# A change to a kernel

A Trainium2 kernel in raw Bass. Each change is traced through the code before it is run; then its result is given, and at the end why.

## The kernel

This version passes the check below. Parts that the changes do not touch are left out, as marked.

~~~python
from contextlib import ExitStack
import concourse.bass as bass
from concourse import mybir
F32 = mybir.dt.float32
F32R = mybir.dt.float32r
U32 = mybir.dt.uint32
ALU = mybir.AluOpType
ACT = mybir.ActivationFunctionType
AX = mybir.AxisListType
P = 128
BANK = 512
LN_EPS = 1e-5
# ... lines 13 to 22 left out
def linear_attention_weights(nc, stack, D, H, F):
    KD = D // P
    w = {}
    for name, cols in (("wq", D), ("wk", D), ("wv", D), ("wo", D), ("rw", H // KD * F)):
        for part in ("hi", "lo"):
            w[f"{name}_{part}"] = stack.enter_context(nc.sbuf_tensor(f"la_{name}_{part}", [P, KD, cols], F32R))
# ... lines 29 to 34 left out
LA_PIECES = ("wq", "wk", "wv", "wo", "rw")
def la_raw(raw, n, w):
    start = sum(w[name + "_hi"].shape[1] * w[name + "_hi"].shape[2] for name in LA_PIECES[:n])
    _, kd, cols = w[LA_PIECES[n] + "_hi"].shape
    return raw[:, start:start + kd * cols].rearrange("p (k n) -> p k n", k=kd)
def load_linear_attention(sp, raw, w, Wq, bq, Wk, bk, Wv, bv, Wo, bo, rw):
    H, DK, F = rw.shape
    KD = Wq.shape[0] // P
    for n, src in enumerate((Wq, Wk, Wv, Wo)):
# ... lines 44 to 54 left out
def zero_linear_attention(nc, raw, w):
    nc.vector.memset(la_raw(raw, 4, w), 0.0).then_inc(w["rw_zeroed"], 1)
    nc.vector.memset(w["bias_rows"][:, :, :].bitcast(F32), 0.0).then_inc(w["rows_zeroed"], 1)
def split_linear_attention_hi(nc, act, raw, w, here):
    act.wait_ge(w["here"], here)
    act.wait_ge(w["rw_zeroed"], 1)
    for n, name in enumerate(LA_PIECES):
        nc.scalar.activation(w[name + "_hi"][:, :, :], la_raw(raw, n, w), ACT.Copy
                             ).then_inc(w["hi_done"], 1)
    act.wait_ge(w["rows_zeroed"], 1)
    for row in (0, 32):
        nc.scalar.activation(w["bias_rows"][row:row + 1, :, :], w["bias_raw"][row:row + 1, :, :], ACT.Copy
                             ).then_inc(w["hi_done"], 1)
def split_linear_attention_lo(nc, dve, raw, w, here):
    dve.wait_ge(w["here"], here)
    for n, name in enumerate(LA_PIECES):
        dve.wait_ge(w["hi_done"], n + 1)
        nc.vector.tensor_tensor(w[name + "_lo"][:, :, :], la_raw(raw, n, w), w[name + "_hi"][:, :, :].bitcast(F32), ALU.subtract
                                ).then_inc(w["lo_done"], 1)
    dve.wait_ge(w["hi_done"], len(LA_PIECES) + 2)
    nc.vector.tensor_tensor(w["bias_rows"][32:33, :, :], w["bias_raw"][32:33, :, :], w["bias_rows"][32:33, :, :].bitcast(F32),
                            ALU.subtract).then_inc(w["lo_done"], 1)
def cross_attention(nc, x, ctx_in, Wq, Wk, Wv, Wo, bo, xres, ident, next_weights, next_inputs):
    NB, NQ, D = x.shape
    _, NC, DC = ctx_in.shape
    INNER = Wq.shape[1]
    DH = 64
    SCALE = DH ** -0.5
    TB = P // NQ
    NT = NB // TB
    UT = 2
    NU = NT // UT
    UTOK = UT * P
# ... lines 88 to 90 left out
    KD = D // P
# ... lines 92 to 95 left out
    with ExitStack() as stack:
        def sb(name, shape, dt=F32):
            return stack.enter_context(nc.sbuf_tensor(name, shape, dt))
        def sem(name):
            return stack.enter_context(nc.semaphore(name))
        raw = sb("xa_raw", [P, 8, BANK])
# ... lines 102 to 137 left out
        score_ps = stack.enter_context(nc.psum_tensor("score_ps", [P, 4, BANK], F32))
        proj_ps = stack.enter_context(nc.psum_tensor("proj_ps", [P, 3, BANK], F32))
        turn_ps = stack.enter_context(nc.psum_tensor("turn_ps", [P, BANK], F32))
        x_here = sem("x_here")
        w_in = sem("w_in")
        ctx_here = [sem("ctx_here0"), sem("ctx_here1")]
        w_hi_done = sem("w_hi_done")
        w_lo_done = sem("w_lo_done")
# ... lines 146 to 182 left out
        NEXT_HERE = 16 * (4 + 2 + 4 + next_inputs[-1].shape[0])
        raw_flat = raw[:, :, :].rearrange("p a n -> p (a n)")
# ... lines 185 to 188 left out
        WEIGHTS = 6
        block = stack.enter_context(nc.Block())
        @block.sync
        def _(sp):
            def load_ctx(t, buf):
                src = ctx_tiles[bass.ds(t, 1), :, :, :].rearrange("a p m d -> p (a m) d")
                sp.dma_start(ctx_nat[buf][:, :, 0:DC], src).then_inc(ctx_here[buf], 16)
                sp.dma_start(ctx_nat[buf][:, :, DC:2 * P], src[:, :, P:DC]).then_inc(ctx_here[buf], 16)
            def load_x(u):
                sp.dma_start(xres[:, bass.ds(UT * u, UT), :], x_tiles[:, bass.ds(UT * u, UT), :]).then_inc(x_here, 16)
            load_x(0)
            load_ctx(0, 0)
            sp.dma_start(raw[:, 0:2, :], Wq.rearrange("(k p) n -> p k n", p=P)).then_inc(w_in, 16)
            for r, w in ((2, Wk), (4, Wv)):
                sp.dma_start(raw[:, r, :], w[0:P, :]).then_inc(w_in, 16)
                for half in range(2):
                    sp.dma_start(raw[half * DR:(half + 1) * DR, r + 1, :], w[P:DC, :]).then_inc(w_in, 16)
            sp.dma_start(raw[:, 6:8, :].rearrange("p a (b n) -> p (a b) n", b=2),
                         Wo.rearrange("(k p) n -> p k n", p=P)).then_inc(w_in, 16)
            for row in (0, 32):
                sp.dma_start(bo_raw[row:row + 1, :], bo.rearrange("(a n) -> a n", a=1)).then_inc(w_in, 16)
            load_ctx(1, 1)
            sp.wait_ge(x_here, 16)
            load_x(1)
            sp.wait_ge(w_hi_done, WEIGHTS)
            sp.wait_ge(w_lo_done, WEIGHTS - 1)
            load_linear_attention(sp, raw_flat, next_weights, *next_inputs)
            def loads(u):
                for a in range(2):
                    sp.wait_ge(ctxT_done, 4 * u + 2 * a - 2)
                    load_ctx(UT * u + a, a)
            with sp.Fori(1, NU - 1) as u:
                loads(u)
                sp.wait_ge(x_here, 16 * u + 16)
                load_x(u + 1)
            loads(NU - 1)
        @block.gpsimd
        def _(pool):
            nc.gpsimd.memset(ident[:, :], 0.0).then_inc(ident_zeroed, 1)
            pool.wait_ge(ident_zeroed, 1)
            nc.gpsimd.affine_select(out=ident[:, :], in_=ident[:, :], compare_op=ALU.not_equal, fill=1.0,
                                    base=0, pattern=[[-1, P]], channel_multiplier=1).then_inc(ident_done, 1)
            pool.wait_ge(ident_done, 1)
            def rstd_of(u):
                pool.wait_ge(var_done, u + 1)
                nc.gpsimd.tensor_tensor(rstd[:, :, :], var_eps[:, :, :], minus_half[:, :, :], ALU.pow
                                        ).then_inc(rstd_done, 1)
            def normalise(t):
                for b in range(TB):
                    pool.wait_ge(inv_done, TB * t + b + 1)
                    nc.gpsimd.tensor_tensor(probs[:, b, :, :], probs[:, b, :, :],
                                            inv_sum[:, b, :].unsqueeze(2).to_broadcast([P, HP, NC]), ALU.mult
                                            ).then_inc(probs_done, 1)
            pool.wait_ge(consts_done, CONSTS)
            rstd_of(0)
            with pool.Fori(0, NU - 1) as u:
                normalise(UT * u)
                rstd_of(u + 1)
                normalise(UT * u + 1)
            for a in range(UT):
                normalise(UT * (NU - 1) + a)
        W_IN = 16 * 10
        weights = [(wq_hi, wq_lo, 0), (wk_hi, wk_lo, 2), (wv_hi, wv_lo, 4)]
# ... lines 252 to 256 left out
        def _(act):
            def ctxT_of(t):
                act.wait_ge(ctx_turned, 2 * t + 1)
                nc.scalar.activation(ctxT_hi[:, :], proj_ps[:, CTX_BANK[0], :], ACT.Copy).then_inc(ctxT_hi_done, 1)
                act.wait_ge(ctx_turned, 2 * t + 2)
                nc.scalar.activation(ctxT_rest[:, :], proj_ps[:, CTX_BANK[1], :], ACT.Copy).then_inc(ctxT_hi_done, 1)
            def kT_of(t, hp):
                act.wait_ge(k_full, HP * t + hp + 1)
                nc.scalar.activation(kT_hi[:, hp, :], proj_ps[:, KEY_BANK[hp], :], ACT.Copy).then_inc(kT_hi_done, 1)
            def v_of(t, buf, m):
                act.wait_ge(v_full, CB * t + m + 1)
                nc.scalar.activation(v_nat[buf][:, m, :], proj_ps[:, VALUE_BANK[m], :], ACT.Copy).then_inc(v_even_done, 1)
# ... lines 269 to 272 left out
            def q_of(u, g):
                act.wait_ge(q_full, 2 * u + g + 1)
                src = turn_ps[:, :].rearrange("p (c i) -> p c i", i=NQ)
                for h in range(2):
                    rows = slice(h * DH, (h + 1) * DH)
                    dst = q_hi[rows, 2 * g:2 * g + 2, :, h * NQ:(h + 1) * NQ].rearrange("p a c i -> p (a c) i")
                    nc.scalar.activation(dst, src[rows], ACT.Copy, scale=SCALE).then_inc(q_hi_done, 1)
# ... lines 280 to 284 left out
            def probsT_of(t, g):
                act.wait_ge(pt_full, 4 * t + g + 1)
                nc.scalar.activation(probsT[:, g, :], turn_ps[:, :], ACT.Copy).then_inc(pt_even_done, 1)
            def oT_of(t):
                for b in range(TB):
                    act.wait_ge(o_full, TB * t + b + 1)
                    for h in range(2):
                        rows = slice(h * DH, (h + 1) * DH)
                        src = score_ps[rows, b, :].rearrange("p (a n) -> p a n", n=P)[:, :, h * NQ:(h + 1) * NQ]
                        nc.scalar.activation(oT_hi[rows, :, b * NQ:(b + 1) * NQ], src, ACT.Copy).then_inc(oT_hi_done, 1)
            act.wait_ge(w_in, W_IN)
            for hi, lo, src in weight_views():
                nc.scalar.activation(hi, src, ACT.Copy).then_inc(w_hi_done, 1)
            act.wait_ge(consts_done, CONSTS)
            act.wait_ge(rows_zeroed, 2)
            for row in (0, 32):
                nc.scalar.activation(bo_rows[row:row + 1, :], bo_raw[row:row + 1, :], ACT.Copy).then_inc(w_hi_done, 1)
# ... lines 302 to 311 left out
            def tile(u, a, last):
# ... lines 313 to 340 left out
                if more:
                    v_of(t + 1, nxt, 2)
                probsT_of(t, 2)
# ... lines 344 to 353 stand in the diff
        def _(dve):
            def moments_of(u):
                for a in range(UT):
                    dve.wait_ge(x_here, 16 * u + 16)
                    nc.vector.bn_stats(stats[:, a, :], slot(xres, UT * u + a)).then_inc(stats_done, 1)
# ... lines 359 to 363 left out
            def xn_of(u):
                dve.wait_ge(rstd_done, u + 1)
                for a in range(UT):
                    nc.vector.tensor_scalar(xn[:, a:a + 1, :], slot(xres, UT * u + a), moments[:, a, 0:1], rstd[:, a, :],
                                            ALU.subtract, ALU.mult).then_inc(xn_done, 1)
            def ctxT_of(t):
                dve.wait_ge(ctxT_hi_done, 2 * t + 1)
                nc.vector.tensor_tensor(ctxT_lo[:, :], proj_ps[:, CTX_BANK[0], :], ctxT_hi[:, :].bitcast(F32), ALU.subtract
                                        ).then_inc(ctxT_done, 1)
                dve.wait_ge(ctxT_hi_done, 2 * t + 2)
                nc.vector.tensor_tensor(ctxT_rest[DR:P, :], proj_ps[DR:P, CTX_BANK[1], :], ctxT_rest[DR:P, :].bitcast(F32),
                                        ALU.subtract).then_inc(ctxT_done, 1)
            def kT_of(t, hp):
                dve.wait_ge(kT_hi_done, HP * t + hp + 1)
                nc.vector.tensor_tensor(kT_lo[:, hp, :], proj_ps[:, KEY_BANK[hp], :], kT_hi[:, hp, :].bitcast(F32),
                                        ALU.subtract).then_inc(kT_done, 1)
# ... lines 380 to 387 left out
            def q_of(u, g):
                src = turn_ps[:, :].rearrange("p (c i) -> p c i", i=NQ)
                for h in range(2):
                    rows = slice(h * DH, (h + 1) * DH)
                    part = [q[rows, 2 * g:2 * g + 2, :, h * NQ:(h + 1) * NQ].rearrange("p a c i -> p (a c) i")
                            for q in (q_hi, q_lo)]
                    dve.wait_ge(q_hi_done, 4 * u + 2 * g + h + 1)
                    nc.vector.scalar_tensor_tensor(out=part[1], in0=src[rows], scalar=SCALE, in1=part[0].bitcast(F32),
                                                   op0=ALU.mult, op1=ALU.subtract).then_inc(q_done, 1)
# ... lines 397 to 407 left out
            def oT_of(t):
                for b in range(TB):
                    for h in range(2):
                        rows = slice(h * DH, (h + 1) * DH)
                        cols = slice(b * NQ, (b + 1) * NQ)
                        src = score_ps[rows, b, :].rearrange("p (a n) -> p a n", n=P)[:, :, h * NQ:(h + 1) * NQ]
                        dve.wait_ge(oT_hi_done, 2 * TB * t + 2 * b + h + 1)
                        nc.vector.tensor_tensor(oT_lo[rows, :, cols], src, oT_hi[rows, :, cols].bitcast(F32),
                                                ALU.subtract).then_inc(oT_done, 1)
            def x_of(t):
                dve.wait_ge(out_full, t + 1)
                dst = slot(xres, t)
                nc.vector.tensor_tensor(dst, turn_ps[:, 0:D].unsqueeze(1), dst, ALU.add).then_inc(x_done, 1)
            nc.vector.memset(minus_half[:, :, :], -0.5).then_inc(consts_done, 1)
            for rows in (ones_rows, bo_rows):
                nc.vector.memset(rows[:, :].bitcast(F32), 0.0).then_inc(rows_zeroed, 1)
# ... lines 424 to 430 left out
            dve.wait_ge(w_in, W_IN)
            for n, (hi, lo, src) in enumerate(weight_views()):
                dve.wait_ge(w_hi_done, n + 1)
                nc.vector.tensor_tensor(lo, src, hi.bitcast(F32), ALU.subtract).then_inc(w_lo_done, 1)
            dve.wait_ge(w_hi_done, WEIGHTS)
            nc.vector.tensor_tensor(bo_rows[32:33, :], bo_raw[32:33, :], bo_rows[32:33, :].bitcast(F32), ALU.subtract
                                    ).then_inc(w_lo_done, 1)
# ... lines 438 to 482 left out
                if not last and a == 0:
                    xn_of(u + 1)
                oT_of(t)
# ... lines 486 to 495 stand in the diff
        @block.tensor
        def _(pe):
            def products(out, pairs):
                for n, (w, m) in enumerate(pairs):
                    ins = nc.tensor.matmul(out, w, m, start=n == 0, stop=n == len(pairs) - 1)
                return ins
            def turn_ctx(u, buf):
# ... lines 503 to 505 left out
                for m in range(CB):
                    ins = nc.tensor.transpose(proj_ps[:, CTX_BANK[0], m * P:(m + 1) * P], ctx_nat[buf][:, m, 0:P], ident[:, :])
                ins.then_inc(ctx_turned, 1)
                for m in range(CB):
                    ins = nc.tensor.transpose(proj_ps[:, CTX_BANK[1], m * P:(m + 1) * P], ctx_nat[buf][:, m, P:2 * P], ident[:, :])
                ins.then_inc(ctx_turned, 1)
            def context_pairs(hi, lo, moving_context, cols):
# ... lines 513 to 599 left out
            pe.wait_ge(w_lo_done, WEIGHTS - 1)
# ... lines 601 to 639 left out
            with pe.Fori(1, NU - 1) as u:
                tile(u, 0, False)
                tile(u, 1, False)
# ... lines 643 to 649 stand in the diff
    UTOK = UT * P
    TB = 2
    ROWS = P // TB
    KD = D // P
    HP = H // 2
    GP = HP // KD
    DV = DK + 1
    PAIR = TB * 2 * DV
    assert GP * P == BANK and 2 * F == P and KD * UTOK == BANK
    with ExitStack() as stack:
        def sb(name, shape, dt=F32):
            return stack.enter_context(nc.sbuf_tensor("la_" + name, shape, dt))
        def sem(name):
            return stack.enter_context(nc.semaphore("la_" + name))
        split = {n: (weights[n + "_hi"], weights[n + "_lo"]) for n in ("wq", "wk", "wv", "wo")}
        rw_hi, rw_lo = weights["rw_hi"], weights["rw_lo"]
        bias_cols, bias_rows = weights["bias_cols"], weights["bias_rows"]
# ... lines 667 to 687 left out
        turn_ps = stack.enter_context(nc.psum_tensor("la_turn_ps", [P, BANK], F32))
        q_ps = stack.enter_context(nc.psum_tensor("la_q_ps", [P, BANK], F32))
        k_ps = stack.enter_context(nc.psum_tensor("la_k_ps", [P, BANK], F32))
        feat_ps = stack.enter_context(nc.psum_tensor("la_feat_ps", [P, 2, BANK], F32))
        sum_ps = stack.enter_context(nc.psum_tensor("la_sum_ps", [P, 2, BANK], F32))
        ends_ps = stack.enter_context(nc.psum_tensor("la_ends_ps", [P, BANK], F32))
# ... lines 694 to 718 left out
        oT_done = sem("oT_done")
        out_full = sem("out_full")
        x_done = sem("x_done")
# ... lines 722 to 727 stand in the diff
                pool.wait_ge(var_done, u + 1)
                nc.gpsimd.tensor_tensor(rstd[:, :, :], var_eps[:, :, :], minus_half[:, :, :], ALU.pow
                                        ).then_inc(rstd_done, 1)
            pool.wait_ge(exponent_done, 1)
            rstd_of(0)
            pool.wait_ge(rstd_done, 1)
            fills = [(ones_rows[:, :].bitcast(F32), 0.0),
                     (v_ones[:, :, :, :, :, :].rearrange("p a c b h d -> p (a c b h d)"), 0.0),
                     (kv[:, :, :, :, :, :].rearrange("p a c b h d -> p (a c b h d)"), 0.0)]
            fills += [(ones_rows[row:row + 1, :].bitcast(F32), 1.0) for row in (0, 32)]
            fills += [(v_ones[b * ROWS:(b + 1) * ROWS, a, :, b, :, DK:DV], 1.0) for a in range(UT) for b in range(TB)]
            for n, (dst, value) in enumerate(fills):
# ... lines 740 to 746 stand in the diff
            def xnT_of(u):
                act.wait_ge(xn_turned, u + 1)
                nc.scalar.activation(xnT_hi[:, :, :].rearrange("p k n -> p (k n)"), turn_ps[:, :], ACT.Copy
                                     ).then_inc(xnT_hi_done, 1)
            def qk_of(u, i):
                act.wait_ge(qk_full[i], u + 1)
                for k in range(KD):
                    src = (q_ps, k_ps)[i][:, k * UTOK:(k + 1) * UTOK]
                    nc.scalar.activation(qk_hi[i][:, k, :], src, ACT.Identity, bias=bias_cols[:, i, k:k + 1]
                                         ).then_inc(qk_hi_done[i], 1)
            def v_of(u):
                act.wait_ge(v_full, u + 1)
                for a in range(UT):
                    for b in range(TB):
                        rows = slice(b * ROWS, (b + 1) * ROWS)
                        src = ends_ps[rows, a * D:(a + 1) * D].rearrange("p (c h d) -> p c h d", h=2, d=DK)
                        nc.scalar.activation(v_ones[rows, a, :, b, :, 0:DK], src, ACT.Copy).then_inc(v_done, 1)
            def kv_of(t, a):
                act.wait_ge(kv_full, t + 1)
                for h in range(2):
                    rows = slice(h * F, (h + 1) * F)
                    src = sum_ps[rows, :, 0:GP * PAIR].rearrange("p g (c n) -> p g c n", n=2 * DV)[:, :, :, h * DV:(h + 1) * DV]
                    dst = kv[rows, a, :, :, h, :].rearrange("p (g c) b d -> p g (c b) d", g=2)
                    nc.scalar.activation(dst, src, ACT.Copy).then_inc(kv_done, 1)
            def oT_of(t, a):
                act.wait_ge(o_turned, t + 1)
                nc.scalar.activation(oT_hi[:, a, :, :].rearrange("p k n -> p (k n)"), (turn_ps, q_ps)[a][:, 0:D],
                                     ACT.Copy).then_inc(oT_hi_done, 1)
# ... lines 775 to 779 left out
            def unit(u, first, last):
                if not first:
                    oT_of(UT * u - 1, 1)
                kv_of(UT * u, 0)
                if not last:
                    xnT_of(u + 1)
                kv_of(UT * u + 1, 1)
                if not last:
                    qk_of(u + 1, 0)
                    qk_of(u + 1, 1)
                oT_of(UT * u, 0)
# ... lines 791 to 797 stand in the diff
        @block.vector
        def _(dve):
            def moments_of(u):
                for a in range(UT):
                    nc.vector.bn_stats(stats[:, a, :], slot(xres, UT * u + a)).then_inc(stats_done, 1)
# ... lines 803 to 807 left out
            def xn_of(u):
                dve.wait_ge(rstd_done, u + 1)
                for a in range(UT):
                    nc.vector.tensor_scalar(xn[:, a:a + 1, :], slot(xres, UT * u + a), moments[:, a, 0:1], rstd[:, a, :],
                                            ALU.subtract, ALU.mult).then_inc(xn_done, 1)
# ... lines 813 to 817 left out
            def qk_of(u, i):
                dve.wait_ge(qk_hi_done[i], KD * u + KD)
                for k in range(KD):
                    nc.vector.scalar_tensor_tensor(out=qk_lo[i][:, k, :], in0=(q_ps, k_ps)[i][:, k * UTOK:(k + 1) * UTOK],
                                                   scalar=bias_cols[:, i, k:k + 1], in1=qk_hi[i][:, k, :].bitcast(F32),
                                                   op0=ALU.add, op1=ALU.subtract).then_inc(qk_done[i], 1)
# ... lines 824 to 831 left out
            def divide(t, a):
                dve.wait_ge(num_full, t + 1)
                for b in range(TB):
                    rows = slice(b * ROWS, (b + 1) * ROWS)
                    src = sum_ps[rows, :, 0:GP * PAIR].rearrange("p g (c b h d) -> p g c b h d", b=TB, h=2, d=DV)
                    nc.vector.tensor_scalar(den[rows, a, :].rearrange("p (g c h) -> p g c h", g=2, h=2),
                                            src[:, :, :, b, :, DK], PHI_EPS, None, ALU.add).then_inc(den_done, 1)
# ... lines 839 to 841 left out
                for b in range(TB):
                    rows = slice(b * ROWS, (b + 1) * ROWS)
                    for g in range(2):
                        src = sum_ps[rows, g, 0:GP * PAIR].rearrange("p (c b h d) -> p c b h d", b=TB, h=2, d=DV)
# ... lines 846 to 865 left out
            def unit(u, first, last):
                k_feat_of(u, 0)
                if not first:
                    oT_of(UT * u - 1, 1)
                k_feat_of(u, 1)
                if not last:
                    moments_of(u + 1)
                    xn_of(u + 1)
                q_feat_of(u, 0)
                q_feat_of(u, 1)
                if not first:
                    x_of(u - 1)
                if not last:
                    xnT_of(u + 1)
                q_feat_of(u, 2)
                q_feat_of(u, 3)
                if not last:
                    qk_of(u + 1, 0)
                divide(UT * u, 0)
                if not last:
                    qk_of(u + 1, 1)
# ... lines 887 to 893 stand in the diff
            x_of(NU - 1)
        @block.tensor
        def _(pe):
            def products(out, pairs):
                for n, (w, m) in enumerate(pairs):
# ... lines 899 to 902 left out
            def turn_xn(u):
                pe.wait_ge(xn_done, UT * u + UT)
                after(pe, oT_done, UT * (u - 1))
                for k in range(KD):
                    for a in range(UT):
                        c = k * UTOK + a * P
                        ins = nc.tensor.transpose(turn_ps[:, c:c + P], xn[:, a, k * P:(k + 1) * P], ident[:, :])
# ... lines 910 to 997 left out
            pe.wait_ge(weights["lo_done"], len(LA_PIECES) + 1)
# ... lines 999 to 1002 left out
            def unit(u, first, last):
                V_DONE = UT * TB * (u + 1)
                k_features(u, 0)
                if not first:
                    project_out(u - 1, 0, V_DONE)
                    turn_o(u - 1, 1, KD * u + KD)
                k_features(u, 1)
                sum_kv(u, 0)
                if not first:
                    project_out(u - 1, 1, V_DONE)
                q_features(u, 0)
                q_features(u, 1)
                if not last:
                    turn_xn(u + 1)
                sum_kv(u, 1)
                q_features(u, 2)
                q_features(u, 3)
                if not last:
                    project_qk(u + 1, 0)
                numerators(u, 0)
                if not last:
                    project_qk(u + 1, 1)
                    project_v(u + 1)
                turn_o(u, 0)
                numerators(u, 1)
            unit(0, True, False)
            with pe.Fori(1, NU - 1) as u:
                unit(u, False, False)
            unit(NU - 1, False, True)
# ... lines 1032 to 1047 stand in the diff
    with ExitStack() as stack:
        def sb(name, shape, dt=F32):
# ... lines 1050 to 1067 stand in the diff
        moments = sb("moments", [P, UT, 2])
        var_eps = sb("var_eps", [P, UT, 1])
        rstd = sb("rstd", [P, UT, 1])
        minus_half = sb("minus_half", [P, UT, 1])
        xn = sb("xn", [P, UT, D])
# ... lines 1073 to 1088 left out
        gatesT = sb("gatesT", [P, UTOK], F32R)
        h = [sb(f"h{i}", [P, KH, UTOK]) for i in range(2)]
        h_hi = [sb(f"h_hi{i}", [P, KH, UTOK], F32R) for i in range(2)]
        h_lo = [sb(f"h_lo{i}", [P, KH, UTOK], F32R) for i in range(2)]
# ... lines 1093 to 1104 stand in the diff
        rstd_done = sem("rstd_done")
        xn_done = sem("xn_done")
        xn_turned = sem("xn_turned")
        xnT_hi_done = sem("xnT_hi_done")
# ... lines 1109 to 1115 left out
        h_full = sem("h_full")
        gelu_done = sem("gelu_done")
        h_hi_done = sem("h_hi_done")
        h_done = sem("h_done")
# ... lines 1120 to 1141 stand in the diff
            sp.wait_ge(stored, 16 * NU)
        @block.gpsimd
        def _(pool):
            nc.gpsimd.iota(expert_ids[:, :, :], pattern=[[0, UT], [1, E]], base=0, channel_multiplier=0,
                           allow_small_or_imprecise_dtypes=True).then_inc(ids_done, 1)
            pool.wait_ge(ids_done, 1)
            pool.wait_ge(consts_done, CONSTS)
            with pool.Fori(0, NU) as u:
# ... lines 1150 to 1160 stand in the diff
                for k in range(KD):
                    act.wait_ge(xn_turned, KD * u + k + 1)
                    nc.scalar.activation(xnT_hi[:, k, :], aux_ps[:, k, :], ACT.Copy).then_inc(xnT_hi_done, 1)
            def exps_of(u):
                act.wait_ge(shifted_done, u + 1)
                nc.scalar.activation(exps[:, :, :], shifted[:, :, :], ACT.Exp).then_inc(exps_done, 1)
            def gatesT_of(u):
                act.wait_ge(gates_turned, u + 1)
                nc.scalar.activation(gatesT[:, :], aux_ps[:, 1, :], ACT.Copy).then_inc(gatesT_done, 1)
            def hidden_of(u, e):
                i = e % 2
                for m in range(KH):
                    act.wait_ge(h_full, KH * (E * u + e) + m + 1)
                    nc.scalar.activation(h[i][:, m, :], h_ps[:, 2 * i + m, :], ACT.Gelu_apprx_tanh,
                                         bias=b_in_cols[:, e, m:m + 1]).then_inc(gelu_done, 1)
# ... lines 1176 to 1186 stand in the diff
                hidden_of(u, 0)
                hidden_of(u, 1)
                gatesT_of(u)
                for e in range(2, E):
                    hidden_of(u, e)
                if not last:
                    xnT_of(u + 1)
                    exps_of(u + 1)
            with act.Fori(0, NU - 1) as u:
                unit(u, False)
            unit(NU - 1, True)
        @block.vector
        def _(dve):
            def moments_of(u):
                for a in range(UT):
                    nc.vector.bn_stats(stats[:, a, :], slot(xres, UT * u + a)).then_inc(stats_done, 1)
# ... lines 1203 to 1207 left out
            def xn_of(u):
                dve.wait_ge(rstd_done, u + 1)
                for a in range(UT):
                    nc.vector.tensor_scalar(xn[:, a:a + 1, :], slot(xres, UT * u + a), moments[:, a, 0:1], rstd[:, a, :],
                                            ALU.subtract, ALU.mult).then_inc(xn_done, 1)
# ... lines 1213 to 1258 left out
            def hidden_of(u, e):
                i = e % 2
                for m in range(KH):
                    dve.wait_ge(h_hi_done, KH * (E * u + e) + m + 1)
                    nc.vector.tensor_tensor(h_lo[i][:, m, :], h[i][:, m, :], h_hi[i][:, m, :].bitcast(F32), ALU.subtract
                                            ).then_inc(h_done, 1)
            def add_expert(u, use, e):
                for j in range(2):
                    dve.wait_ge(y_full, 2 * (USES * u + use) + j + 1)
                    after(dve, y_done, 2 * USES * u + max(2 * use + j - 1, 0))
                    for i in range(2):
                        a = 2 * j + i
                        dst = slot(xres, UT * u + a)
                        ins = nc.vector.scalar_tensor_tensor(out=dst, in0=y_ps[:, j, i * D:(i + 1) * D].unsqueeze(1),
# ... lines 1273 to 1275 left out
            def add_biases(u, use):
                for j in range(2):
                    dve.wait_ge(y_full, 2 * (USES * u + use) + j + 1)
                    dve.wait_ge(y_done, 2 * USES * u + max(2 * use + j - 1, 0))
                    dst = xres[:, bass.ds(UT * u + 2 * j, 2), :]
# ... lines 1281 to 1303 stand in the diff
                hidden_of(u, 1)
                add_expert(u, 0, 0)
                add_biases(u, 1)
                for e in range(2, E):
                    hidden_of(u, e)
                    add_expert(u, e, e - 1)
                    if not last and e == 3:
                        moments_of(u + 1)
                    if not last and e == 4:
                        xn_of(u + 1)
                if not last:
                    xnT_of(u + 1)
                add_expert(u, E, E - 1)
                if not last:
                    shift_of(u + 1)
                    gates_of(u + 1)
            unit(0, False)
# ... lines 1321 to 1324 left out
        def _(pe):
# ... lines 1326 to 1363 left out
            def outputs(u, use, e):
                i = e % 2
                pe.wait_ge(h_done, KH * (E * u + e) + KH)
                for j in range(2):
                    after(pe, y_done, 2 * USES * u + max(2 * use + j - 1, 0))
                    for n in range(2):
                        tok = slice((2 * j + n) * P, (2 * j + n + 1) * P)
                        ins = products(y_ps[:, j, n * D:(n + 1) * D],
                                       [pair for k in range(KH) for pair in
                                        three(h_hi[i][:, k, tok], h_lo[i][:, k, tok], wout_hi[:, e, k, :], wout_lo[:, e, k, :])])
                    ins.then_inc(y_full, 1)
            def biases(u, use):
                pe.wait_ge(gatesT_done, u + 1)
                for j in range(2):
                    pe.wait_ge(y_done, 2 * USES * u + max(2 * use + j - 1, 0))
                    for n in range(2):
                        tok = slice((2 * j + n) * P, (2 * j + n + 1) * P)
                        ins = nc.tensor.matmul(y_ps[:, j, n * D:(n + 1) * D], gatesT[:, tok], b_out_rows[:, :],
                                               start=True, stop=True)
# ... lines 1383 to 1389 stand in the diff
                hidden(u, 1)
                outputs(u, 0, 0)
                turn_gates(u)
                hidden(u, 2)
                biases(u, 1)
                outputs(u, 2, 1)
                for e in range(3, E):
                    hidden(u, e)
                    outputs(u, e, e - 1)
                if not last:
                    turn_xn(u + 1, 0)
                    turn_xn(u + 1, 1)
                outputs(u, E, E - 1)
                if not last:
                    logits(u + 1)
            unit(0, False)
            with pe.Fori(1, NU - 1) as u:
                unit(u, False)
            unit(NU - 1, True)
def perceiver_block(nc, x, ctx, xattn, attn, ffn, out):
    NT = x.shape[0] * x.shape[1] // P
    with ExitStack() as stack:
        xres = stack.enter_context(nc.sbuf_tensor("xres", [P, NT, x.shape[2]], F32))
        ident = stack.enter_context(nc.sbuf_tensor("ident", [P, P], F32))
# ... lines 1414 to 1421 stand in the diff
_FFN = ["L0_ffn_router_w", "L0_ffn_w_in", "L0_ffn_b_in", "L0_ffn_w_out", "L0_ffn_b_out"]
def kernel(**inputs):
    import numpy as _np
# ... lines 1425 to 1428 left out
    for name in ["x", "ctx_768"] + _XATTN + _ATTN + _FFN:
        a = _np.ascontiguousarray(inputs[name])
        arrays[f"in_{name}"] = a
        aps[name] = nc.dram_tensor(f"in_{name}", a.shape, mybir.dt.from_np(a.dtype), kind="ExternalInput").ap()
    out = nc.dram_tensor("out", inputs["x"].shape, F32, kind="ExternalOutput").ap()
# ... lines 1434 to 1436 left out
~~~

## The check

Each version is built for the chip and then run in the instruction-level simulator with its race detector on. The run must end, and the outputs must be finite and agree with the reference within bounds. A version can fail by a data race, a semaphore race, a deadlock, NaN or inf, wrong values, a read of memory that it has not written, or a refusal by the build. The simulator fills memory that was never written with NaN and refuses most reads of bytes that still belong to an earlier tile.

## Change 1, to the kernel above

~~~diff
--- before.py
+++ after.py
@@ -344,10 +344,10 @@
                 oT_of(t)
             tile(0, 0, False)
             tile(0, 1, False)
-            split_linear_attention_hi(nc, act, raw_flat, next_weights, NEXT_HERE)
             with act.Fori(1, NU - 1) as u:
                 tile(u, 0, False)
                 tile(u, 1, False)
+            split_linear_attention_hi(nc, act, raw_flat, next_weights, NEXT_HERE)
             tile(NU - 1, 0, True)
             tile(NU - 1, 1, True)
         @block.vector
@@ -486,10 +486,10 @@
             tile(0, 0, False)
             zero_linear_attention(nc, raw_flat, next_weights)
             tile(0, 1, False)
-            split_linear_attention_lo(nc, dve, raw_flat, next_weights, NEXT_HERE)
             with dve.Fori(1, NU - 1) as u:
                 tile(u, 0, False)
                 tile(u, 1, False)
+            split_linear_attention_lo(nc, dve, raw_flat, next_weights, NEXT_HERE)
             tile(NU - 1, 0, True)
             tile(NU - 1, 1, True)
             x_of(NT - 1)
@@ -643,7 +643,62 @@
             tile(NU - 1, 0, True)
             tile(NU - 1, 1, True)
             project_out(NT - 1)
-def linear_attention(nc, weights, D, H, DK, F, xres, ident):
+MOE_LANE = 32
+def mixture_weights(nc, stack, E, D, H):
+    KD, KH = D // P, H // P
+    w = {}
+    def sb(name, shape, dt=F32):
+        w[name] = stack.enter_context(nc.sbuf_tensor("moe_" + name, shape, dt))
+    sb("raw_in", [P, E, KD, H])
+    sb("raw_out", [P, E, KH, D])
+    for part in ("hi", "lo"):
+        sb("win_" + part, [P, E, KD, H], F32R)
+        sb("wout_" + part, [P, E, KH, D], F32R)
+        sb("router_" + part, [P, KD, E], F32R)
+    sb("raw_router", [P, KD, E])
+    sb("b_in_cols", [P, E, KH])
+    sb("b_out_raw", [P, D])
+    sb("b_out_rows", [P, D], F32R)
+    for name in ("here", "zeroed", "hi_done", "lo_done", "small_hi_done", "small_lo_done"):
+        w[name] = stack.enter_context(nc.semaphore("moe_w_" + name))
+    w["HERE"] = 16 * (3 * E + KD + 3)
+    return w
+def load_mixture(sp, w, router_w, w_in, b_in, w_out, b_out):
+    E, KD = w_in.shape[0], w_in.shape[1] // P
+    for e in range(E):
+        sp.dma_start(w["raw_in"][:, e, :, :], w_in[e].rearrange("(k p) n -> p k n", p=P)).then_inc(w["here"], 16)
+        sp.dma_start(w["raw_out"][:, e, :, :], w_out[e].rearrange("(k p) n -> p k n", p=P)).then_inc(w["here"], 16)
+        sp.dma_start(w["b_in_cols"][:, e, :], b_in[e].rearrange("(k p) -> p k", p=P),
+                     allow_slow_non_contiguous=True).then_inc(w["here"], 16)
+    for k in range(KD):
+        sp.dma_start(w["raw_router"][:, k, :], router_w[k * P:(k + 1) * P, :]).then_inc(w["here"], 16)
+    sp.wait_ge(w["zeroed"], 1)
+    for n in range(3):
+        sp.dma_start(w["b_out_raw"][n * MOE_LANE:n * MOE_LANE + E, :], b_out).then_inc(w["here"], 16)
+def split_expert_hi(nc, act, w, e):
+    act.wait_ge(w["here"], w["HERE"])
+    for part, raw in (("win_hi", "raw_in"), ("wout_hi", "raw_out")):
+        nc.scalar.activation(w[part][:, bass.ds(e, 1), :, :].rearrange("p e k n -> p (e k n)"),
+                             w[raw][:, bass.ds(e, 1), :, :].rearrange("p e k n -> p (e k n)"), ACT.Copy
+                             ).then_inc(w["hi_done"], 1)
+def split_expert_lo(nc, pool, w, e):
+    for n, (hi, lo, raw) in enumerate((("win_hi", "win_lo", "raw_in"), ("wout_hi", "wout_lo", "raw_out"))):
+        pool.wait_ge(w["hi_done"], 2 * e + n + 1)
+        views = [w[name][:, bass.ds(e, 1), :, :].rearrange("p e k n -> p (e k n)") for name in (lo, raw, hi)]
+        nc.gpsimd.tensor_tensor(views[0], views[1], views[2].bitcast(F32), ALU.subtract).then_inc(w["lo_done"], 1)
+def split_small_hi(nc, act, w):
+    act.wait_ge(w["here"], w["HERE"])
+    nc.scalar.activation(w["router_hi"][:, :, :], w["raw_router"][:, :, :], ACT.Copy).then_inc(w["small_hi_done"], 1)
+    act.wait_ge(w["zeroed"], 1)
+    nc.scalar.activation(w["b_out_rows"][:, :], w["b_out_raw"][:, :], ACT.Copy).then_inc(w["small_hi_done"], 1)
+def split_small_lo(nc, dve, w):
+    dve.wait_ge(w["small_hi_done"], 2)
+    nc.vector.tensor_tensor(w["router_lo"][:, :, :], w["raw_router"][:, :, :], w["router_hi"][:, :, :].bitcast(F32),
+                            ALU.subtract).then_inc(w["small_lo_done"], 1)
+    rows = slice(2 * MOE_LANE, 3 * MOE_LANE)
+    nc.vector.tensor_tensor(w["b_out_rows"][rows, :], w["b_out_raw"][rows, :], w["b_out_rows"][rows, :].bitcast(F32),
+                            ALU.subtract).then_inc(w["small_lo_done"], 1)
+def linear_attention(nc, weights, D, H, DK, F, xres, ident, next_weights, next_inputs):
     NT = xres.shape[1]
     UT = 2
     NU = NT // UT
@@ -722,6 +777,11 @@
         CONSTS = 3 + 2 + UT * TB
         FEATS = 2 * UT + HP // 2
         block = stack.enter_context(nc.Block())
+        E = next_inputs[1].shape[0]
+        assert E + 1 < NU - 1
+        @block.sync
+        def _(sp):
+            load_mixture(sp, next_weights, *next_inputs)
         @block.gpsimd
         def _(pool):
             def rstd_of(u):
@@ -740,7 +800,11 @@
                 after(pool, consts_done, n)
                 nc.gpsimd.memset(dst, value).then_inc(consts_done, 1)
             pool.wait_ge(consts_done, CONSTS)
-            with pool.Fori(1, NU) as u:
+            with pool.Fori(1, E + 1) as u:
+                rstd_of(u)
+                split_expert_lo(nc, pool, next_weights, u - 1)
+            pool.wait_ge(next_weights["lo_done"], 2 * E)
+            with pool.Fori(E + 1, NU) as u:
                 rstd_of(u)
         @block.scalar
         def _(act):
@@ -791,7 +855,11 @@
                 if not last:
                     v_of(u + 1)
             unit(0, True, False)
-            with act.Fori(1, NU - 1) as u:
+            with act.Fori(1, E + 1) as u:
+                unit(u, False, False)
+                split_expert_hi(nc, act, next_weights, u - 1)
+            split_small_hi(nc, act, next_weights)
+            with act.Fori(E + 1, NU - 1) as u:
                 unit(u, False, False)
             unit(NU - 1, False, True)
             oT_of(UT * NU - 1, 1)
@@ -887,7 +955,11 @@
                 oT_of(UT * u, 0)
                 divide(UT * u + 1, 1)
             unit(0, True, False)
-            with dve.Fori(1, NU - 1) as u:
+            nc.vector.memset(next_weights["b_out_raw"][:, :], 0.0).then_inc(next_weights["zeroed"], 1)
+            with dve.Fori(1, E + 1) as u:
+                unit(u, False, False)
+            split_small_lo(nc, dve, next_weights)
+            with dve.Fori(E + 1, NU - 1) as u:
                 unit(u, False, False)
             unit(NU - 1, False, True)
             oT_of(UT * NU - 1, 1)
@@ -1032,16 +1104,16 @@
             project_out(NU - 1, 0, UT * TB * NU)
             turn_o(NU - 1, 1, KD * NU)
             project_out(NU - 1, 1, UT * TB * NU)
-def mixture(nc, router_w, w_in, b_in, w_out, b_out, xres, ident, out):
-    E, D, H = w_in.shape
+def mixture(nc, weights, xres, ident, out):
+    _, E, KD, H = weights["raw_in"].shape
+    D = KD * P
     TOP = 2
     NT = xres.shape[1]
     UT = 4
     NU = NT // UT
     UTOK = UT * P
-    KD = D // P
     KH = H // P
-    LANE = 32
+    LANE = MOE_LANE
     USES = E + 1
     assert UTOK == BANK and 2 * D == BANK and TOP == 2
     out_tiles = out.rearrange("(t b) q d -> (b q) t d", b=P // out.shape[1])
@@ -1050,18 +1122,9 @@
             return stack.enter_context(nc.sbuf_tensor("moe_" + name, shape, dt))
         def sem(name):
             return stack.enter_context(nc.semaphore("moe_" + name))
-        raw_in = sb("raw_in", [P, E, KD, H])
-        raw_out = sb("raw_out", [P, E, KH, D])
-        win_hi = sb("win_hi", [P, E, KD, H], F32R)
-        win_lo = sb("win_lo", [P, E, KD, H], F32R)
-        wout_hi = sb("wout_hi", [P, E, KH, D], F32R)
-        wout_lo = sb("wout_lo", [P, E, KH, D], F32R)
-        raw_router = sb("raw_router", [P, KD, E])
-        router_hi = sb("router_hi", [P, KD, E], F32R)
-        router_lo = sb("router_lo", [P, KD, E], F32R)
-        b_in_cols = sb("b_in_cols", [P, E, KH])
-        b_out_raw = sb("b_out_raw", [P, D])
-        b_out_rows = sb("b_out_rows", [P, D], F32R)
+        win_hi, win_lo, wout_hi, wout_lo = (weights[n] for n in ("win_hi", "win_lo", "wout_hi", "wout_lo"))
+        router_hi, router_lo = weights["router_hi"], weights["router_lo"]
+        b_in_cols, b_out_rows = weights["b_in_cols"], weights["b_out_rows"]
         expert_ids = sb("expert_ids", [P, UT, E])
         scratch = sb("scratch", [P, 1])
         stats = sb("stats", [P, UT, 6])
@@ -1093,12 +1156,9 @@
         h_ps = stack.enter_context(nc.psum_tensor("moe_h_ps", [P, 4, BANK], F32))
         y_ps = stack.enter_context(nc.psum_tensor("moe_y_ps", [P, 2, BANK], F32))
         aux_ps = stack.enter_context(nc.psum_tensor("moe_aux_ps", [P, 2, BANK], F32))
-        w_here = sem("w_here")
         zeroed = sem("zeroed")
         ids_done = sem("ids_done")
         consts_done = sem("consts_done")
-        w_hi_done = sem("w_hi_done")
-        w_lo_done = sem("w_lo_done")
         stats_done = sem("stats_done")
         moments_done = sem("moments_done")
         var_done = sem("var_done")
@@ -1120,22 +1180,11 @@
         y_full = sem("y_full")
         y_done = sem("y_done")
         stored = sem("stored")
-        W_HERE = 16 * (2 * E + KD + E + 3)
         CONSTS = 1
         ROUTE = 5 + 2 * UT + 7
         block = stack.enter_context(nc.Block())
         @block.sync
         def _(sp):
-            for e in range(E):
-                sp.dma_start(raw_in[:, e, :, :], w_in[e].rearrange("(k p) n -> p k n", p=P)).then_inc(w_here, 16)
-                sp.dma_start(raw_out[:, e, :, :], w_out[e].rearrange("(k p) n -> p k n", p=P)).then_inc(w_here, 16)
-                sp.dma_start(b_in_cols[:, e, :], b_in[e].rearrange("(k p) -> p k", p=P),
-                             allow_slow_non_contiguous=True).then_inc(w_here, 16)
-            for k in range(KD):
-                sp.dma_start(raw_router[:, k, :], router_w[k * P:(k + 1) * P, :]).then_inc(w_here, 16)
-            sp.wait_ge(zeroed, 3)
-            for n in range(3):
-                sp.dma_start(b_out_raw[n * LANE:n * LANE + E, :], b_out).then_inc(w_here, 16)
             with sp.Fori(0, NU) as u:
                 sp.wait_ge(y_done, 2 * USES * u + 2 * USES)
                 sp.dma_start(out_tiles[:, bass.ds(UT * u, UT), :], xres[:, bass.ds(UT * u, UT), :]).then_inc(stored, 16)
@@ -1150,11 +1199,6 @@
                 pool.wait_ge(var_done, u + 1)
                 nc.gpsimd.tensor_tensor(rstd[:, :, :], var_eps[:, :, :], minus_half[:, :, :], ALU.pow
                                         ).then_inc(rstd_done, 1)
-        pieces = [(router_hi[:, :, :], router_lo[:, :, :], raw_router[:, :, :])]
-        for e in range(E):
-            pieces.append((win_hi[:, e, :, :], win_lo[:, e, :, :], raw_in[:, e, :, :]))
-            pieces.append((wout_hi[:, e, :, :], wout_lo[:, e, :, :], raw_out[:, e, :, :]))
-        WEIGHTS = len(pieces) + 1
         @block.scalar
         def _(act):
             def xnT_of(u):
@@ -1176,11 +1220,6 @@
                 for m in range(KH):
                     act.wait_ge(gelu_done, KH * (E * u + e) + m + 1)
                     nc.scalar.activation(h_hi[i][:, m, :], h[i][:, m, :], ACT.Copy).then_inc(h_hi_done, 1)
-            act.wait_ge(w_here, W_HERE)
-            for hi, lo, src in pieces:
-                nc.scalar.activation(hi, src, ACT.Copy).then_inc(w_hi_done, 1)
-            act.wait_ge(zeroed, 3)
-            nc.scalar.activation(b_out_rows[:, :], b_out_raw[:, :], ACT.Copy).then_inc(w_hi_done, 1)
             xnT_of(0)
             exps_of(0)
             def unit(u, last):
@@ -1281,23 +1320,13 @@
                     nc.vector.tensor_tensor(dst, y_ps[:, j, :].rearrange("p (i n) -> p i n", i=2), dst, ALU.add
                                             ).then_inc(y_done, 1)
             nc.vector.memset(minus_half[:, :, :], -0.5).then_inc(consts_done, 1)
-            nc.vector.memset(b_out_raw[:, :], 0.0).then_inc(zeroed, 1)
-            nc.vector.memset(b_out_rows[:, :].bitcast(F32), 0.0).then_inc(zeroed, 1)
             nc.vector.memset(gate_parts[:, :, :], 0.0).then_inc(zeroed, 1)
             moments_of(0)
             xn_of(0)
-            dve.wait_ge(w_here, W_HERE)
-            for n, (hi, lo, src) in enumerate(pieces):
-                dve.wait_ge(w_hi_done, n + 1)
-                nc.vector.tensor_tensor(lo, src, hi.bitcast(F32), ALU.subtract).then_inc(w_lo_done, 1)
-            dve.wait_ge(w_hi_done, WEIGHTS)
-            rows = slice(2 * LANE, 3 * LANE)
-            nc.vector.tensor_tensor(b_out_rows[rows, :], b_out_raw[rows, :], b_out_rows[rows, :].bitcast(F32), ALU.subtract
-                                    ).then_inc(w_lo_done, 1)
             xnT_of(0)
             shift_of(0)
             dve.wait_ge(ids_done, 1)
-            dve.wait_ge(zeroed, 3)
+            dve.wait_ge(zeroed, 1)
             gates_of(0)
             def unit(u, last):
                 hidden_of(u, 0)
@@ -1383,7 +1412,8 @@
                     ins.then_inc(y_full, 1)
             turn_xn(0, 0)
             turn_xn(0, 1)
-            pe.wait_ge(w_lo_done, WEIGHTS)
+            pe.wait_ge(weights["small_lo_done"], 2)
+            pe.wait_ge(weights["lo_done"], 2 * E)
             logits(0)
             def unit(u, last):
                 hidden(u, 0)
@@ -1414,8 +1444,9 @@
         H, DK, F = attn[-1].shape
         weights = linear_attention_weights(nc, stack, x.shape[2], H, F)
         cross_attention(nc, x, ctx, *xattn, xres, ident, weights, attn)
-        linear_attention(nc, weights, x.shape[2], H, DK, F, xres, ident)
-        mixture(nc, *ffn, xres, ident, out)
+        expert_weights = mixture_weights(nc, stack, *ffn[1].shape)
+        linear_attention(nc, weights, x.shape[2], H, DK, F, xres, ident, expert_weights, ffn)
+        mixture(nc, expert_weights, xres, ident, out)
 _XATTN = ["L0_xattn_Wq", "L0_xattn_Wk", "L0_xattn_Wv", "L0_xattn_Wo", "L0_xattn_bo"]
 _ATTN = ["L0_attn_Wq", "L0_attn_bq", "L0_attn_Wk", "L0_attn_bk", "L0_attn_Wv", "L0_attn_bv", "L0_attn_Wo", "L0_attn_bo",
          "L0_attn_rw"]
~~~

### Trace

**Step 1. Hunks in order.**
- Cross attention, ACT and DVE: `split_linear_attention_hi` and `_lo` move from before the middle `Fori` to after it. Touches `raw_flat`, `la_*_hi/lo`, `bias_rows`, `here`, `hi_done`, `lo_done`.
- New helpers: `mixture_weights` (buffers `moe_raw_in` to `moe_b_out_rows`, six semaphores `moe_w_*`), `load_mixture`, `split_expert_hi/lo`, `split_small_hi/lo`.
- `linear_attention` gains two arguments and a `block.sync` body that runs `load_mixture`.
- Its Pool loop is cut at `E + 1`; the first part adds `split_expert_lo(…, u - 1)` after `rstd_of(u)`, followed by a wait on `lo_done`.
- Its ACT loop is cut at `E + 1`; the first part adds `split_expert_hi(…, u - 1)` after `unit(u)`, then `split_small_hi`.
- Its DVE body gains the `b_out_raw` memset and `split_small_lo`; the loop is cut likewise.
- `mixture` loses its weight buffers, DMAs, splits and three semaphores; `zeroed` is now waited at 1; PE waits on `small_lo_done` 2 and `lo_done` 2E.
- `perceiver_block` calls `mixture_weights` between the two attention stages.

**Step 2. Moved splits in cross attention.** Could the move make a cycle? The ACT split waits on `here` at NEXT_HERE and on `rw_zeroed`. `zero_linear_attention` still runs on DVE between `tile(0, 0)` and `tile(0, 1)`, earlier than either wait. The loads are issued by SP before its own loop. The DVE split waits on `hi_done` 1 to 5 and 7, which ACT raises after its loop, at a point matching DVE's. Between the ACT loop end and its split, nothing needs `la_*_lo`; its printed reader is PE in the next stage, behind `pe.wait_ge(weights["lo_done"], len(LA_PIECES) + 1)`. The move holds on what is printed.

**Step 3. Names and counts of the new loads.** Do the names clash? `mixture` drops `raw_in` and the other eleven buffers that `mixture_weights` creates under the same `moe_` prefix, and drops `w_here`, `w_hi_done`, `w_lo_done`. The remaining `moe_zeroed` differs from `moe_w_zeroed`. The count `HERE = 16 * (3 * E + KD + 3)` matches 3 DMAs per expert, KD router DMAs and 3 bias DMAs. Only the full total is awaited, so partial DMA counts cannot mislead a wait. The bias DMAs wait for `zeroed` 1, raised by the DVE memset of `b_out_raw` after `unit(0)`, so the memset and the DMAs are ordered.

**Step 4. The Pool loop, first trip.** The lines are:
`rstd_of(u)`: `pool.wait_ge(var_done, u + 1)` and one `then_inc(rstd_done, 1)`;
`split_expert_lo(nc, pool, next_weights, u - 1)`: `pool.wait_ge(w["hi_done"], 2 * e + n + 1)`.
Before the loop, `rstd_of(0)` brings `rstd_done` to 1. At u=1, `var_done` must reach 2; DVE's `unit(0)` runs `moments_of(1)`, so this opens, and `rstd_done` becomes 2. Then, with e=0 and n=0, Pool waits for `hi_done` 1. Who raises it, and what must come first? The only increment of that semaphore is in `split_expert_hi`, on ACT.

**Step 5. The ACT side.** ACT's loop at u=1 runs `unit(1, False, False)` and only afterwards `split_expert_hi(…, 0)`. Inside `unit(1)`, after `oT_of(1, 1)` and `kv_of(2, 0)`, comes `xnT_of(u + 1)`, that is `xnT_of(2)`, with `act.wait_ge(xn_turned, u + 1)` at value 3. So `hi_done` stays 0 until the third turn of `xn` is finished.

**Step 6. The turn needs `xn_of(2)`.** PE's `unit(1)` calls `turn_xn(2)`, which begins `pe.wait_ge(xn_done, UT * u + UT)`, value 6. Each `xn_of` adds UT=2: `xn_of(0)` and `xn_of(1)` give 4, so `xn_of(2)` is required. DVE calls it in `unit(1)` as `xn_of(u + 1)`, beginning `dve.wait_ge(rstd_done, u + 1)`, value 3.

**Step 7. Who gives the third `rstd_done`?** The increments so far are `rstd_of(0)` and `rstd_of(1)`: total 2. The third is `rstd_of(2)`, the first statement of Pool's trip u=2. Pool cannot reach it: it is held in trip u=1 on `hi_done` 1. The Trainium skill says GpSimd's queue is strict FIFO, so the later `rstd` instruction cannot pass the held subtraction.

The ring is: Pool waits for `hi_done` 1; ACT must pass `xn_turned` 3 first; PE must pass `xn_done` 6 first; DVE must pass `rstd_done` 3 first; that is Pool's next trip.

**Step 8. Can slack open the ring?** Could an increment already be ahead? In the old code, `pool.Fori(1, NU)` ran `rstd_of(u)` freely, so trip 2 followed `var_done` 3 with nothing from ACT between. Now two ACT-dependent waits stand there. `var_done` 3 comes from `moments_of(2)` in DVE `unit(1)`, which precedes `xn_of(2)`; that value may well arrive, but Pool is not there to use it. The `rstd` buffer is single and no printed line of this stage writes it apart from `rstd_of`. Could the turn be satisfied otherwise? `xn_turned` at value 3 needs u=2 by the wait's own formula; the increment line in `turn_xn` lies in the part left out, but each turn is gated by `xn_done` 6 for `u=2`, and `xnT_of(0)` and `xnT_of(1)` use values 1 and 2. An increment of one per turn is what those waits require. No schedule or timing breaks the cycle, for every edge is a fixed program-order or semaphore edge.

**Step 9. Remaining places.** `split_small_lo`: DVE waits `small_hi_done` 2, raised by ACT after its first loop; DVE needs nothing later from itself for that in the printed lines beyond its completed `unit(E)`, so this edge alone looks sound. The mixture reads `b_in_cols` on ACT, which waited for HERE in the split; PE is gated by both low-part semaphores.

The Pool subtraction takes three SBUF operands with fp32-size elements and no PSUM, legal for that engine by the memory rules. Whether a register-indexed slice accepts `.bitcast(F32)` is the builder's matter; nothing printed refuses it. `b_out_rows` loses its zeroing, but the whole buffer is written by the ACT copy from a fully zeroed `b_out_raw`, so no unwritten bytes remain there.

The SBUF total cannot be formed, since several allocations and the input shapes are left out; the weight buffers now live through the linear attention, which leaves some doubt about space.

**Step 10. Weighing.** The ring of steps 4 to 7 holds on every schedule and is met in the first trip of the split loop. A build refusal for space or a view rule would come earlier but has no printed support. The forecast is that all four compute engines stop in unit 1 of the linear attention and the run ends as a deadlock.

Verdict before the run: it deadlocks (chance of passing: 3 in 100).

### Result

The version deadlocked.

~~~text
DeadlockException: Deadlock detected!
simulate(): machine quiescent with 8 timeline(s) still parked — deadlock:
  Core 0: PE waits for DVE, DVE waits for PL, PL waits for ACT, ACT waits for PE.
  The program has branches, so an instruction said to be still to come may never run.
  Core 0: PE is stuck at I-3062 (EventSemaphore, just before kernel.py:981): la_xn_done (Sem160) is 4 and must be >= 6. DVE I-2515 (TensorScalarPtr, kernel.py:879) would add 1, but DVE is stuck at it; 3 more instructions would add to it.
  Core 0: DVE is stuck at I-2515 (TensorScalarPtr, kernel.py:879): la_rstd_done (Sem159) is 2 and must be >= 3. PL I-2188 (TensorTensor, kernel.py:789) adds 1 on each pass of its loop, and PL is stuck in that loop at I-5674; 1 more instruction would add to it.
  Core 0: PL is stuck at I-5674 (FusedRegOps, just before kernel.py:688): moe_w_hi_done (Sem150) is 0 and must be >= 1. ACT I-2315 (Activation, kernel.py:681) would add 1, but comes 14 instructions after I-2285, where ACT is stuck; 1 more instruction would add to it.
  Core 0: ACT is stuck at I-2285 (Activation, kernel.py:813): la_xn_turned (Sem161) is 2 and must be >= 3. PE I-3066 (Matmult, kernel.py:981) would add 1, but comes 4 instructions after I-3062, where PE is stuck.
  Core 0: SP is stuck at I-3321 (EventSemaphore, just after kernel.py:677): barrier_Pool_Activation_PE_DVE_SP_release (Sem97) is 0 and must be >= 1. PL I-3
~~~

## Trying a fix

Steps 4 to 7 found this ring. In the message PE lacks la_xn_done 6, DVE lacks la_rstd_done 3, PL lacks moe_w_hi_done 1 and ACT lacks la_xn_turned 3. The repair must raise hi_done before ACT's unit(u); Pool's work stays unchanged.

~~~diff
--- before.py
+++ after.py
@@ -857,6 +857,6 @@
             unit(0, True, False)
             with act.Fori(1, E + 1) as u:
+                split_expert_hi(nc, act, next_weights, u - 1)
                 unit(u, False, False)
-                split_expert_hi(nc, act, next_weights, u - 1)
             split_small_hi(nc, act, next_weights)
             with act.Fori(E + 1, NU - 1) as u:
~~~

ACT raises both counts for expert u - 1 before unit(u), so Pool can subtract and reach rstd_of(u + 1). The copy needs only the loads, whose memset follows DVE's unit(0); that unit needs rstd_of(1), which Pool issues before its split. No count or buffer size changes. The remaining risk is a fault in the later small splits or the mixture stage, which the deadlock hid; the printed waits there look sufficient. Chance of passing: 88 in 100.

The patched version passed the check.

The run confirms the forecast: the ring is gone, and no second fault showed in the small splits or the mixture; the patched version was not run on a chip. The patch cures the fault and keeps the whole change. It gives up an overlap: ACT waits for all expert loads before `unit(1)`, not after it. The try's "must raise hi_done before ACT's unit(u)" is too strict: with Pool's work unchanged, `hi_done` need only be raised ahead of `xnT_of(u + 1)`. Calling `split_expert_hi` there, inside ACT's `unit` and in trips 1 to E only, would also open the ring by the printed waits; that placement was not run.

## Why change 1 failed

The deciding rule comes from the code: a wait in one engine's program order must not stand ahead of an increment on which the awaited event depends. Before the change, Pool's loop held only `rstd_of(u)`, with no wait on ACT's weight copies. A chip would hang too: the Trainium skill names an unsatisfiable set of semaphore waits as a cause of hangs, and these waits are in the program itself.

The trace in hindsight. The forecast was right, and steps 4 to 7 decided it. Step 10 is false in "all four compute engines stop in unit 1": Pool has no unit; it stops in trip u=1 of its own loop, while ACT, PE and DVE stop in unit 1. Step 8's inference of one `xn_turned` per turn rested on left-out lines; the message's "would add 1" for PE's I-3066 and the value 2 support it. The result settles the doubts on space and on the indexed `.bitcast(F32)`: the failing version was built and reached simulation, and the patched version passed.

To carry over. When a split with a cross-engine wait is added to a loop that also feeds a software pipeline running one unit ahead, check whether the awaited engine must first receive that loop's next-trip increment.
